# A change to a kernel

A Trainium2 kernel in Tile for eight cores. Each change is traced through the code before it is run; then its result is given, and at the end why.

## The inputs

From the reference program:

~~~python
kernel_name = 'mk_adj_resnorm_d2_adj_r2_eb3365'
~~~

The reference program's inputs, by name, type and shape, before any split over the cores:

~~~text
x: bfloat16 [3072, 128]
adj: bfloat16 [3072, 3072]
L0_gnn_w_h: bfloat16 [384, 128]
L0_gnn_w_hf: bfloat16 [256, 128]
L0_gnn_wq: bfloat16 [2, 128, 128]
L0_gnn_wk: bfloat16 [2, 128, 128]
L0_gnn_wv: bfloat16 [2, 128, 128]
L0_gnn_ffn_w: bfloat16 [2, 128, 128]
L0_gnn_ffn_b: bfloat16 [2, 128]
L1_gnn_W0: bfloat16 [3, 128, 128]
L1_gnn_b0: bfloat16 [128]
L1_gnn_W1: bfloat16 [3, 128, 128]
L1_gnn_b1: bfloat16 [128]
~~~

## The kernel

This version passes the check below.

~~~python
import concourse.bass as bass
from concourse import mybir
from concourse.masks import make_identity
BF = mybir.dt.bfloat16
F32 = mybir.dt.float32
ACT = mybir.ActivationFunctionType
ALU = mybir.AluOpType
R, T, P = 8, 3, 128
GROUPS = [list(range(8))]
ORDER = [(0, 0), (0, 1), (1, 0), (1, 1), (0, 2), (1, 2), (2, 0), (2, 1), (2, 2)]
ORDERED = {mybir.EngineType.PE, mybir.EngineType.Activation, mybir.EngineType.DVE, mybir.EngineType.Pool}
def input_shard_spec():
    return {"adj": (("core_a", "core_b", "hbm"), None)}
def kernel(tc, ins, outs):
    nc = tc.nc
    out = outs[0]
    with (
        tc.sbuf_pool(name="const", bufs=1) as cp,
        tc.sbuf_pool(name="work", bufs=2) as wp,
        tc.psum_pool(name="psum", bufs=2) as pp,
        tc.tile_pool(name="dram", bufs=1, space=bass.MemoryType.DRAM) as dp,
    ):
        Body(tc, nc, ins, out, cp, wp, pp, dp).run()
class Body:
    def __init__(self, tc, nc, ins, out, cp, wp, pp, dp):
        self.tc, self.nc, self.ins, self.out = tc, nc, ins, out
        self.cp, self.wp, self.pp, self.dp = cp, wp, pp, dp
    def c(self, shape, dt, name):
        return self.cp.tile(shape, dt, name=name, tag=name)
    def w(self, shape, dt, name, bufs=2):
        return self.wp.tile(shape, dt, name=name, tag=name, bufs=bufs)
    def bank(self, k, shape, dt, name):
        self.nps = getattr(self, "nps", 0) + 1
        return self.pp.tile(shape, dt, name=f"{name}_{self.nps}", tag=f"ps{self.nps}", bufs=1, offset=2048 * k)
    def big(self, shape, dt, name):
        self.kb = (getattr(self, "kb", -1) + 1) % len(self.slots)
        return self.bank(2 * self.slots[self.kb], shape, dt, name)
    def rot(self, shape, dt, name):
        self.kr = (getattr(self, "kr", -1) + 1) % len(self.rots)
        return self.bank(self.rots[self.kr], shape, dt, name)
    def att_ps(self, shape, dt, name):
        return self.bank(6, shape, dt, name)
    def misc(self, shape, dt, name="misc"):
        self.kmm = (getattr(self, "kmm", -1) + 1) % len(self.miscs)
        return self.bank(self.miscs[self.kmm], shape, dt, name)
    def m1(self, shape, dt, name):
        if self.late:
            self.km = 13 - getattr(self, "km", 6)
            return self.bank(self.km, shape, dt, name)
        return self.misc(shape, dt, name)
    def warm(self, n, rhs, lhs=None):
        ps = self.att_ps([P, 512], F32, "warm")
        for _ in range(n):
            self.nc.tensor.matmul(ps[:, :rhs.shape[-1]], rhs[:, :P] if lhs is None else lhs, rhs, start=True, stop=True)
    def load(self):
        nc, ins = self.nc, self.ins
        self.A = [self.c([P, 3072], BF, f"A{c}") for c in range(T)]
        adj = ins["adj"][:, :].rearrange("(p t) j -> p t j", t=T)
        self.xall = self.c([P, R, T, P], BF, "xall")
        x = ins["x"][:, :].rearrange("(r p t) f -> p r (t f)", r=R, t=T)
        xv = self.xall[:].rearrange("p r t f -> p r (t f)")
        sy, ac = nc.sync, nc.scalar
        for h, q in enumerate((sy, ac)):
            q.dma_start(out=xv[:, h * 4:(h + 1) * 4], in_=x[:, h * 4:(h + 1) * 4])
        self.wh = self.c([P, 3, P], BF, "wh")
        ac.dma_start(out=self.wh[:], in_=ins["L0_gnn_w_h"][:, :].rearrange("(i p) f -> p i f", p=P))
        self.whf = self.c([P, 2, P], BF, "whf")
        ac.dma_start(out=self.whf[:], in_=ins["L0_gnn_w_hf"][:, :].rearrange("(i p) f -> p i f", p=P))
        for h in range(2):
            sy.dma_start(out=self.A[0][:, h * 1536:(h + 1) * 1536], in_=adj[:, 0, h * 1536:(h + 1) * 1536])
        self.nat = {}
        sy.dma_start(out=self.A[1][:], in_=adj[:, 1, :])
        for n in ("wk", "wv", "wq", "ffn_w"):
            self.nat[n] = self.c([P, 2, P], BF, "nat_" + n)
            if n == "ffn_w":
                sy.dma_start(out=self.A[2][:], in_=adj[:, 2, :])
            sy.dma_start(out=self.nat[n][:], in_=ins["L0_gnn_" + n][:, :, :].rearrange("b o f -> o b f"))
        self.fb = self.c([1, 2, P], BF, "fb")
        sy.dma_start(out=self.fb[:], in_=ins["L0_gnn_ffn_b"][:, :].rearrange("(o b) f -> o b f", o=1))
        self.W = {}
        for l in range(2):
            self.W[l] = self.c([P, 3, P], BF, f"W{l}")
            sy.dma_start(out=self.W[l][:], in_=ins[f"L1_gnn_W{l}"][:, :, :].rearrange("k f o -> f k o"))
        self.bb = self.c([1, P], BF, "bb")
        sy.dma_start(out=self.bb[:], in_=ins["L1_gnn_b0"][:].rearrange("(o f) -> o f", o=1))
        sy.dma_start(out=self.b1[0:1, :], in_=ins["L1_gnn_b1"][:].rearrange("(o f) -> o f", o=1))
    def consts(self):
        nc = self.nc
        self.idb = self.c([P, P], BF, "idb")
        self.idf = self.c([P, P], F32, "idf")
        make_identity(nc, self.idb[:])
        make_identity(nc, self.idf[:])
        self.wz = self.c([P, P], BF, "wz")
        nc.vector.memset(self.wz[:], 0.5)
        self.mhalf = self.c([P, 1], F32, "mhalf")
        nc.vector.memset(self.mhalf[:], -0.5)
        self.mone = self.c([P, 1], F32, "mone")
        nc.vector.memset(self.mone[:], -1.0)
        self.xe = self.c([P, P + 1], F32, "xe")
        nc.vector.memset(self.xe[:, P:], (1e-6 * P) ** 0.5)
        self.ones = self.c([2, P], BF, "ones")
        nc.vector.memset(self.ones[:], 1.0)
        iot = self.c([P, 24], mybir.dt.int32, "iot")
        nc.gpsimd.iota(iot[:], pattern=[[1, 24]], base=0, channel_multiplier=0)
        self.iota = self.c([P, 24], F32, "iota")
        nc.gpsimd.tensor_copy(self.iota[:], iot[:])
        self.st = [self.c([P, 9], F32, f"st{i}") for i in range(2 * T)]
        for st in self.st:
            nc.gpsimd.memset(st[:, 6:8], 0.0)
            nc.gpsimd.memset(st[:, 8:9], 1e-5 * P)
        warm = self.c([P, 1], F32, "warmt")
        nc.scalar.activation(warm[:], self.mhalf[:], ACT.Tanh)
        self.warm(26, self.wz[:])
        pid = nc.scalar.partition_id()
        self.xl = self.c([P, T * P], BF, "xl")
        nc.scalar.copy(
            self.xl[:], self.xall[:].rearrange("p r t f -> p r (t f)")[:, bass.ds(pid, 1), :].rearrange("p o f -> p (o f)")
        )
    def setup(self):
        nc = self.nc
        V, S, PE = nc.vector, nc.scalar, nc.tensor
        G = self.att_ps([P, 512], F32, "G")
        for i in range(24):
            s = self.xall[:, i // 3, i % 3, :]
            PE.matmul(G[:, :P], s, s, start=(i == 0), stop=(i == 23))
        Gf = self.c([P, P], F32, "Gf")
        V.tensor_copy(Gf[:], G[:, :P])
        ps = self.rot([P, 3, P], BF, "xlps")
        for c in range(T):
            PE.transpose(ps[:, c, :], self.xl[:, c * P:(c + 1) * P], self.idb[:])
        xlT = self.c([P, 3, P], BF, "xlT")
        xlTf = self.c([P, 3, P], F32, "xlTf")
        S.copy(xlTf[:], ps[:])
        self.adj_quarter(0, 0)
        self.adj_quarter(0, 1)
        gx = self.rot([P, T * P], F32, "Gx")
        for c in range(T):
            PE.matmul(gx[:, c * P:(c + 1) * P], xlTf[:, c, :], Gf[:], start=True, stop=True)
        cn2 = self.c([P, T], F32, "cn2")
        rcn = self.c([P, T], F32, "rcn")
        for c in range(T):
            junk = self.w([P, P], F32, "junk")
            V.tensor_tensor_reduce(junk[:], gx[:, c * P:(c + 1) * P], self.xl[:, c * P:(c + 1) * P], 1.0, 0.0, ALU.mult, ALU.add, cn2[:, c:c + 1])
        nc.gpsimd.tensor_tensor(rcn[:], cn2[:], self.mhalf[:].to_broadcast([P, T]), ALU.pow)
        S.copy(xlT[:], ps[:])
        self.adj_quarter(0, 2)
        self.adj_quarter(0, 3)
        wps = self.rot([P, 4, P], BF, "wtps")
        for i, src in enumerate((self.whf[:, 0, :], self.whf[:, 1, :], self.wh[:, 1, :], self.wh[:, 2, :])):
            PE.transpose(wps[:, i, :], src, self.idb[:])
        wt = self.c([P, 4, P], BF, "wt")
        V.tensor_copy(wt[:], wps[:])
        self.xlT, self.wt = xlT, wt
        self.gxs = self.c([P, T, P], F32, "gxs")
        for c in range(T):
            S.mul(self.gxs[:, c, :], gx[:, c * P:(c + 1) * P], rcn[:, c:c + 1])
    def attw(self, b):
        nc, V = self.nc, self.nc.vector
        ps = self.rot([P, 3, P], BF, f"wt_{b}")
        for i, n in enumerate(("wk", "wv", "wq")):
            nc.tensor.transpose(ps[:, i, :], self.nat[n][:, b, :], self.idb[:])
        wqd = self.c([P, 2, 2, 64], BF, f"wqd{b}")
        wkd = self.c([P, 2, 2, 64], BF, f"wkd{b}")
        wv = self.c([P, P], BF, f"wv{b}")
        hd = [ps[:, i, :].rearrange("p (h d) -> p h d", h=2) for i in (0, 2)]
        for d in range(2):
            V.tensor_copy(wkd[:, :, d, :], hd[0])
        V.tensor_copy(wv[:], ps[:, 1, :])
        for d in range(2):
            V.tensor_copy(wqd[:, :, d, :], hd[1])
        self.wqd.append(wqd)
        self.wkd.append(wkd)
        self.wv.append(wv)
    def ffw(self):
        ps = self.rot([P, 2, P], BF, "ffps")
        for b in range(2):
            self.nc.tensor.transpose(ps[:, b, :], self.nat["ffn_w"][:, b, :], self.idb[:])
        ff = self.c([P, 2, P], F32, "ff")
        self.nc.vector.tensor_copy(ff[:], ps[:])
        self.ffT = [ff[:, b, :] for b in range(2)]
        yield
        ps = self.rot([P, 2], F32, "bbps")
        self.nc.tensor.matmul(ps[:, 0:1], self.bb[:], self.ones[0:1, 0:1], start=True, stop=True)
        self.nc.tensor.matmul(ps[:, 1:2], self.fb[:, 0, :], self.ones[0:1, 0:1], start=True, stop=True)
        self.b0T = self.c([P, 1], F32, "b0T")
        self.nc.vector.tensor_copy(self.b0T[:], ps[:, 0:1])
        self.nfb = self.c([P, 1], F32, "nfb")
        self.nc.vector.tensor_scalar(self.nfb[:], ps[:, 1:2], -1.0, None, ALU.mult)
        yield
        ps = self.rot([P, P], F32, "fbps")
        self.nc.tensor.matmul(ps[:], self.ones[0:1, :], self.fb[:, 1, :], start=True, stop=True)
        self.fbb = self.c([P, P], F32, "fbb")
        self.nfbb = self.c([P, P], F32, "nfbb")
        self.nc.vector.tensor_copy(self.fbb[:], ps[:])
        self.nc.vector.tensor_scalar(self.nfbb[:], ps[:], -1.0, None, ALU.mult)
        yield
        ctr = self.c([P, P], BF, "ctr")
        self.nc.gpsimd.tensor_scalar(ctr[:], self.idb[:], -1.0 / P, None, ALU.add)
        ps = self.rot([P, P], F32, "W2cps")
        self.nc.tensor.matmul(ps[:], ctr[:], self.W2x[0][:], start=True, stop=True)
        self.W2c = self.c([P, P], BF, "W2c")
        self.nc.vector.tensor_copy(self.W2c[:], ps[:])
        yield
    def adj_quarter(self, c, u):
        nc = self.nc
        A = self.A[c][:].rearrange("q (r p t) -> q r t p", r=R, t=T)
        if u == 0:
            self.adjT.append(self.c([P, R, T, P], BF, f"adjT{c}"))
        ps = self.rot([P, 2 * T, P], BF, "adjps")
        for i in range(2):
            for t in range(T):
                nc.tensor.transpose(ps[:, i * T + t, :], A[:, u * 2 + i, t, :], self.idb[:])
        dst = self.adjT[c][:, u * 2:u * 2 + 2, :, :].rearrange("p r t n -> p (r t) n")
        (nc.vector.tensor_copy if u % 2 and (c, u) != (2, 3) else nc.scalar.copy)(dst, ps[:])
    def y_part(self, c, hook=None):
        nc, PE = self.nc, self.nc.tensor
        Y = self.rot([P, P], F32, "Yps")
        for i in range(24):
            if i == 12 and hook:
                hook()
            if c == 0 and i == 12:
                Wps = self.rot([P, 2 * P], F32, "Wps")
                PE.matmul(Wps[:], self.wh[:, 0, :], self.wt[:, 0:2, :].rearrange("p a b -> p (a b)"), start=True, stop=True)
                self.Wf = self.c([P, 2 * P], F32, "Wf")
                nc.vector.tensor_copy(self.Wf[:], Wps[:])
            PE.matmul(Y[:], self.xall[:, i // T, i % T, :], self.adjT[c][:, i // T, i % T, :], start=(i == 0), stop=False)
        PE.matmul(Y[:], self.gxs[:, c, :], self.idf[:], start=False, stop=True)
        Yf = self.w([P, P], F32, "Yf")
        nc.vector.tensor_copy(Yf[:], Y[:])
        self.Yf[c] = Yf
    def f_part(self, c):
        nc, PE, V = self.nc, self.nc.tensor, self.nc.vector
        f0 = self.rot([P, P], F32, "f0")[:]
        PE.matmul(f0, self.wt[:, 2, :], self.xlT[:, c, :], start=True, stop=False)
        PE.matmul(f0, self.Wf[:, :P], self.Yf[c][:], start=False, stop=True)
        r0 = self.w([P, P], F32, "r0")
        V.tensor_scalar(r0[:], f0, 0.0, None, ALU.max)
        f12 = self.rot([P, 2, P], F32, "f12")
        f1, f2 = f12[:, 0, :], f12[:, 1, :]
        PE.matmul(f2, self.wt[:, 3, :], self.xlT[:, c, :], start=True, stop=True)
        PE.matmul(f1, self.Wf[:, P:], self.Yf[c][:], start=True, stop=True)
        t1 = self.w([P, P], F32, "t1")
        V.tensor_tensor(t1[:], r0[:], f1, ALU.mult)
        xh = self.w([P, P], BF, "xTh", bufs=3)
        V.tensor_tensor(xh[:], t1[:], f2, ALU.add)
        xT = self.c([P, P], F32, f"x0_{c}")
        V.tensor_tensor(xT[:], t1[:], f2, ALU.add)
        self.xT[c], self.xh[c] = xT, xh
    def send(self, dst, src, sem, pat):
        self.nsend += 1
        self.cc.remote_dma_broadcast_einops(dst, src, remote_sem=sem, repeat=pat, local_sem=self.s_loc)
        self.sent.append(src)
    def prepare(self, b, c):
        nc, V = self.nc, self.nc.vector
        xh = self.xh[c]
        kk = self.misc([P, 3 * P], F32, "kk")
        for h in range(2):
            nc.tensor.matmul(kk[:, h * P:(h + 1) * P], self.wkd[b][:, h, :, :].rearrange("p a d -> p (a d)"), xh[:], start=True, stop=True)
        nc.tensor.matmul(kk[:, 2 * P:], xh[:], self.wv[b][:], start=True, stop=True)
        kv = self.c([P, 3 * P], BF, f"kv{b}{c}")
        V.tensor_copy(kv[:], kk[:])
        self.send(self.KV[b][c][:], kv[:, :2 * P], self.s_kv[b][c], "R p f -> S p R f")
        self.cc.wait_inc(self.s_kv[b][c], 16, acquire=[self.KV[b][c][:]])
        self.send(self.VV[b][c][:], kv[:, 2 * P:], self.s_vv[b][c], "R p f -> S p R f")
        self.cc.wait_inc(self.s_vv[b][c], 16, acquire=[self.VV[b][c][:]])
        xlo = self.w([P, P], BF, "xTl")
        V.tensor_tensor(xlo[:], self.xT[c][:], xh[:], ALU.subtract)
        yield
        qps = self.misc([P, 2 * P], F32, "qps")
        for h in range(2):
            w = self.wqd[b][:, h, :, :].rearrange("p a d -> p (a d)")
            nc.tensor.matmul(qps[:, h * P:(h + 1) * P], w, xh[:], start=True, stop=False)
            nc.tensor.matmul(qps[:, h * P:(h + 1) * P], w, xlo[:], start=False, stop=True)
        QQ = self.c([P, 2 * P], BF, f"QQ{b}{c}")
        V.tensor_copy(QQ[:], qps[:])
        V.tensor_tensor(QQ[64:, :], qps[64:, :], QQ[64:, :], ALU.subtract)
        self.QQ[b, c] = QQ
        yield
    def epilogue(self, b, c, att):
        nc, V = self.nc, self.nc.vector
        last = (b, c) == (1, T - 1)
        cp = nc.scalar.copy if last else V.tensor_copy
        af = self.w([P, P], F32, "af")
        cp(af[:], att)
        if b == 0:
            xpb = self.w([P, P], F32, "xpb")
            V.tensor_scalar(xpb[:], self.xT[c][:], self.nfb[:], None, ALU.subtract)
        yield 2 if b else 3
        if last:
            self.km = 6
        ps = self.m1([P, P], F32, "aT")[:]
        nc.tensor.transpose(ps, af[:], self.idf[:])
        if last:
            z = self.m1([P, P], F32, "z")
            nc.tensor.matmul(z[:], self.ones[0:1, :], self.fb[:, b, :], start=True, stop=False)
        aT = self.w([P, P], F32, "aTs")
        cp(aT[:], ps)
        yield 1 if b else 2
        if not last:
            z = self.m1([P, P], F32, "z")
        if b == 0:
            nc.tensor.matmul(z[:], self.ffT[b], aT[:], start=True, stop=True)
            xh = self.w([P, P], BF, "xTh", bufs=3)
            V.scalar_tensor_tensor(xh[:], z[:], self.nfb[:], xpb[:], ALU.max, ALU.add)
            xT = self.c([P, P], F32, f"x1_{c}")
            V.scalar_tensor_tensor(xT[:], z[:], self.nfb[:], xpb[:], ALU.max, ALU.add)
            self.xT[c], self.xh[c] = xT, xh
            yield 2
            for _ in self.prepare(1, c):
                yield 2
            xp = self.m1([P, P], F32, "xn1ps")
            nc.tensor.transpose(xp[:], xT[:], self.idf[:])
            xn = self.c([P, P], F32, f"xn1_{c}")
            if c < T - 1:
                V.tensor_tensor(xn[:], xp[:], self.fbb[:], ALU.add)
            else:
                V.tensor_copy(xn[:], xp[:])
            self.xN[c] = xn
            return
        x = self.xe[:, :P] if last else self.c([P, P], F32, f"x2_{c}")
        zm = self.w([P, P], F32, "zm")
        junk = self.w([P, P], F32, "junk")
        fl2 = self.w([P, 1], F32, "fl2")
        rfl = self.w([P, 1], F32, "rfl")
        xb = self.c([P, P], BF, f"xb{c}")
        xn = self.w([P, P], F32, "xn")
        xs = self.c([P, 2 * P], BF, f"xns{c}")
        if last:
            nc.tensor.matmul(z[:], aT[:], self.ffT[b], start=False, stop=True)
            nc.scalar.activation(zm[:], z[:], ACT.Relu)
            nc.gpsimd.tensor_tensor(x[:], zm[:], self.xN[c][:], ALU.add)
            nc.scalar.activation(self.w([P, P + 1], F32, "junke")[:], self.xe[:], ACT.Square, accum_out=fl2[:])
            nc.gpsimd.tensor_tensor(rfl[:], fl2[:], self.mhalf[:], ALU.pow)
            yield 1
            nc.scalar.mul(xn[:], x[:], rfl[:])
        else:
            nc.tensor.matmul(z[:], aT[:], self.ffT[b], start=True, stop=True)
            V.tensor_tensor(zm[:], z[:], self.nfbb[:], ALU.max)
            V.tensor_tensor(x[:], zm[:], self.xN[c][:], ALU.add)
            V.tensor_tensor_reduce(junk[:], x[:], x[:], 1.0, 1e-6 * P, ALU.mult, ALU.add, fl2[:])
            nc.gpsimd.tensor_tensor(rfl[:], fl2[:], self.mhalf[:], ALU.pow)
            yield 3
            V.tensor_scalar(xn[:], x[:], rfl[:], None, ALU.mult)
        nc.gpsimd.tensor_copy(xb[:], x[:])
        yield 1 + c
        ps = self.m1([P, P], F32, "xnT")
        nc.tensor.transpose(ps[:], xn[:], self.idf[:])
        cp(xs[:, :P], ps[:])
        hi, lo = (x[:] for x in self.XN[c])
        self.send(hi, xs[:, :P], self.s_xn[c][0], "R p f -> S p R f")
        if c:
            self.cc.wait_inc(self.s_xn[c][0], 16, acquire=[hi])
        if last:
            yield 1
        V.tensor_tensor(xs[:, P:], ps[:], xs[:, :P], ALU.subtract)
        self.xns[c] = xs
        self.send(lo, xs[:, P:], self.s_xn[c][1], "R p f -> S p R f")
        if c:
            self.cc.wait_inc(self.s_xn[c][1], 16, acquire=[lo])
        else:
            self.cc.wait_inc(self.s_xn[c][1], 32, acquire=[hi, lo])
        self.send(self.XD[c * R * P:(c + 1) * R * P, :].rearrange("(r p) f -> r p f", r=R), xb[:], self.s_xd, "R p f -> S R p f")
        if last:
            self.cc.wait_inc(self.s_xd, 48, acquire=[self.XD[:, :]])
    def advance(self, g):
        d = next(g, None)
        if d is None:
            self.side.remove(g)
        else:
            self.due[g] = self.half + d
    def halfstep(self):
        self.half += 1
        for g in list(self.side):
            if self.due[g] <= self.half:
                self.advance(g)
    def score(self, un):
        nc = self.nc
        b, c, t, u = un
        sc = self.big([P, 4, 2, P], F32, "sc")
        for i in range(4):
            for h in range(2):
                nc.tensor.matmul(sc[:, i, h, :], self.KV[b][t][:, u * 4 + i, h * P:(h + 1) * P], self.QQ[b, c][:, h * P:(h + 1) * P], start=True, stop=True)
        S = self.w([P, 4, 2, P], BF, "S", bufs=4)
        nc.scalar.activation(S[:], sc[:], ACT.Tanh)
        return S
    def av(self, un, S):
        nc = self.nc
        b, c, t, u = un
        if (b, c) not in self.att:
            self.att[b, c] = self.bank(5 + (b + c) % 2, [P, P], F32, "att")
            self.seen[b, c] = 0
        att = self.att[b, c]
        for i in range(4):
            for h in range(2):
                k = self.seen[b, c]
                self.seen[b, c] += 1
                nc.tensor.matmul(
                    att[:, h * 64:(h + 1) * 64], S[:, i, h, :],
                    self.VV[b][t][:, u * 4 + i, h * 64:(h + 1) * 64],
                    start=(k == 0), stop=(k == 47), skip_group_check=True,
                )
        if self.seen[b, c] == 48:
            g = self.epilogue(b, c, att[:])
            self.side.append(g)
            self.advance(g)
    def unit(self):
        un = self.units.pop(0)
        self.pend.append((un, self.score(un)))
        self.halfstep()
        if len(self.pend) > 2:
            self.av(*self.pend.pop(0))
        self.halfstep()
    def fill(self, n, data, k=3):
        ps = self.bank(k, [P, 512], F32, "fill")
        for _ in range(n):
            self.nc.tensor.matmul(ps[:], self.idb[:], data[:, :512], start=True, stop=True)
    def attention(self):
        while len(self.units) > 1:
            self.unit()
        un = self.units.pop(0)
        self.pend.append((un, self.score(un)))
    def cos(self):
        nc, V = self.nc, self.nc.vector
        self.slots = [0, 1, 2]
        self.cand = [self.c([P, T, 8], F32, f"cand{c}") for c in range(T)]
        self.ci = [self.c([P, T, 8], mybir.dt.uint32, f"ci{c}") for c in range(T)]
        self.Zt = [self.c([P, T], F32, f"Zt{c}") for c in range(T)]
        self.kb = 1
        exs = [self.c([P, 1024], BF, f"ex{i}") for i in range(2)]
        def mm(i, ps, *parts):
            c, t = ORDER[i]
            lh, ll = self.xns[c][:, :P], self.xns[c][:, P:]
            hi, lo = self.XN[t]
            for part, u in parts:
                w = slice(u * 4, (u + 1) * 4)
                if part == "hi":
                    nc.tensor.matmul(ps[:, u, :], lh, hi[:, w, :], start=True, stop=False)
                    nc.tensor.matmul(ps[:, u, :], ll, hi[:, w, :], start=False, stop=False)
                else:
                    nc.tensor.matmul(ps[:, u, :], lh, lo[:, w, :], start=False, stop=True)
        def vmax(i, ps):
            c, t = ORDER[i]
            V.max(self.cand[c][:, t, :], ps[:].rearrange("p a b -> p (a b)"))
        def soft(i, ps):
            c, t = ORDER[i]
            nm = self.w([P, 1], F32, "nm")
            nc.scalar.mul(nm[:], self.cand[c][:, t, 0:1], -1.0)
            nc.scalar.activation(exs[i % 2][:], ps[:].rearrange("p a b -> p (a b)"), ACT.Exp, bias=nm[:], scale=1.0, accum_out=self.Zt[c][:, t:t + 1])
        def index(i, ps):
            c, t = ORDER[i]
            V.max_index(self.ci[c][:, t, :], self.cand[c][:, t, :], ps[:].rearrange("p a b -> p (a b)"))
        n = len(ORDER)
        ps = [None] * n
        def scan(i):
            ps[i] = self.big([P, 2, 512], F32, "cosps")
            mm(i, ps[i], ("hi", 0), ("hi", 1), ("lo", 0), ("lo", 1))
        def to(g, mark):
            while next(g) != mark:
                pass
        def zipped(gs, mark):
            gs = list(gs)
            while gs:
                for g in list(gs):
                    if next(g) == mark:
                        gs.remove(g)
        top = {c: self.top3(c) for c in range(T)}
        self.halfstep()
        while self.side:
            self.halfstep()
        scan(0)
        while self.pend:
            self.av(*self.pend.pop(0))
        (tail,) = self.side
        self.late = True
        vmax(0, ps[0])
        ps[1] = self.big([P, 2, 512], F32, "cosps")
        mm(1, ps[1], ("hi", 0))
        self.advance(tail)
        mm(1, ps[1], ("hi", 1), ("lo", 0), ("lo", 1))
        index(0, ps[0])
        self.advance(tail)
        soft(0, ps[0])
        self.advance(tail)
        scan(2)
        vmax(1, ps[1])
        index(1, ps[1])
        self.advance(tail)
        soft(1, ps[1])
        vmax(2, ps[2])
        index(2, ps[2])
        soft(2, ps[2])
        scan(3)
        self.advance(tail)
        vmax(3, ps[3])
        index(3, ps[3])
        soft(3, ps[3])
        g0, g1, g2 = (self.top3(c) for c in range(T))
        scan(4)
        vmax(4, ps[4])
        to(g0, "max")
        index(4, ps[4])
        to(g0, "rank")
        soft(4, ps[4])
        scan(5)
        vmax(5, ps[5])
        to(g0, "pos")
        for _ in range(2):
            next(g0)
        to(g1, "max")
        to(g0, "A")
        index(5, ps[5])
        to(g1, "rank")
        soft(5, ps[5])
        next(g0)
        to(g1, "pos")
        next(g0)
        next(g1)
        next(g1)
        to(g0, "B")
        to(g1, "A")
        scan(6)
        vmax(6, ps[6])
        next(g1)
        next(g0)
        next(g1)
        next(g0)
        to(g1, "B")
        to(g0, "C")
        scan(7)
        vmax(7, ps[7])
        soft(7, ps[7])
        scan(8)
        vmax(8, ps[8])
        next(g1)
        next(g0)
        to(g1, "C")
        index(6, ps[6])
        to(g2, "max")
        to(g0, "S")
        index(7, ps[7])
        soft(6, ps[6])
        to(g0, "D")
        to(g0, "E")
        to(g2, "rank")
        to(g2, "pos")
        index(8, ps[8])
        to(g2, "A")
        next(g1)
        to(g1, "S")
        to(g0, "F")
        soft(8, ps[8])
        self.mid = lambda mark: to(g1, mark)
        self.rest = lambda mark: to(g2, mark)
        self.both = lambda mark: zipped((g0, g1), mark)
    def top3(self, c):
        nc, V = self.nc, self.nc.vector
        cand, Zt = self.cand[c], self.Zt[c]
        cf = cand[:].rearrange("p t e -> p (t e)")
        v8 = self.w([P, 8], F32, "v8")
        V.max(v8[:], cf)
        yield "max"
        nv = self.w([P, 1], F32, "nv")
        nc.scalar.mul(nv[:], v8[:, 0:1], -1.0)
        wt = self.w([P, T], F32, "wtz")
        nc.scalar.activation(wt[:], cand[:, :, 0], ACT.Exp, bias=nv[:], scale=1.0)
        e3 = self.w([P, 3], F32, "e3")
        nc.scalar.activation(e3[:], v8[:, 0:3], ACT.Exp, bias=nv[:], scale=1.0)
        pos = self.w([P, 8], mybir.dt.uint32, "pos")
        V.max_index(pos[:], v8[:], cf)
        yield "rank"
        posf = self.w([P, 3], F32, "posf")
        ofs = self.w([P, 3], mybir.dt.uint32, "ofs")
        if c == T - 1:
            yield "pos"
        V.tensor_copy(posf[:], pos[:, 0:3])
        V.tensor_scalar(ofs[:], pos[:, 0:3], 24, 7, ALU.bitwise_and, ALU.logical_shift_left)
        if c < T - 1:
            yield "pos"
        ci = self.ci[c][:].rearrange("p t e -> p (t e)")
        nb, idxf = [], []
        def pick(k):
            junk = self.w([P, 24], F32, "junk24")
            idxf.append(self.w([P, 1], F32, f"idxf{k}"))
            V.scalar_tensor_tensor(junk[:], self.iota[:], posf[:, k:k + 1], ci, ALU.is_equal, ALU.mult, accum_out=idxf[k][:])
        def gather(k):
            idx = self.w([P, 1], mybir.dt.uint32, f"idx{k}")
            V.tensor_tensor(idx[:], idxf[k][:], ofs[:, k:k + 1], ALU.add)
            g = self.w([P, P], BF, f"nb{k}", bufs=3)
            nc.gpsimd.indirect_dma_start(
                out=g[:], out_offset=None, in_=self.XD[:, :],
                in_offset=bass.IndirectOffsetOnAxis(ap=idx[:], axis=0),
            )
            nb.append(g)
        pick(0)
        yield
        pick(1)
        yield
        gather(0)
        pick(2)
        yield
        gather(1)
        gather(2)
        yield "A"
        Z = self.w([P, 1], F32, "Z")
        jz = self.w([P, T], F32, "jz")
        V.tensor_tensor_reduce(jz[:], wt[:], Zt[:], 1.0, 0.0, ALU.mult, ALU.add, Z[:])
        yield
        rz = self.w([P, 1], F32, "rz")
        V.reciprocal(rz[:], Z[:])
        yield
        nrz = self.w([P, 1], F32, "nrz")
        nc.scalar.mul(nrz[:], rz[:], -1.0)
        cw = self.w([P, 3], F32, "cw")
        cs = self.w([P, 1], F32, "cs")
        nc.scalar.activation(cw[:], e3[:], ACT.Exp, bias=nrz[:], scale=rz[:], accum_out=cs[:])
        yield "B"
        rc = self.w([P, 1], F32, "rc")
        V.reciprocal(rc[:], cs[:])
        yield
        cwn = self.w([P, 3], F32, "cwn")
        V.tensor_scalar(cwn[:], cw[:], rc[:], None, ALU.mult)
        yield
        yield "N"
        dg = self.w([P, 3, P], BF, "dg", bufs=3)
        for k in range(3):
            nc.scalar.mul(dg[:, k, :], self.idb[:], cwn[:, k:k + 1])
        yield "C"
        own = self.bank((6, 7, 6)[c], [P, 3, P], F32, "yps")
        two = self.bank(5, [P, 3, P], F32, "ypsT") if c else own
        y, yT, up = own[:, 0, :], two[:, 1, :], two[:, 2, :]
        xl = self.xl[:, c * P:(c + 1) * P]
        nc.tensor.matmul(y[:], self.idb[:], xl, start=True, stop=False)
        for k in range(3):
            nc.tensor.matmul(y[:], dg[:, k, :], nb[k][:], start=False, stop=(k == 2))
        nc.tensor.matmul(yT[:], xl, self.idb[:], start=True, stop=False)
        for k in range(3):
            nc.tensor.matmul(yT[:], nb[k][:], dg[:, k, :], start=False, stop=(k == 2))
        ys = self.w([P, P], BF, "ysT")
        mv, rs = yield from self.stats(self.st[c], y, lambda: nc.scalar.copy(ys[:], yT[:]))
        yield "S"
        nc.tensor.matmul(up[:], ys[:], self.W2c[:], start=True, stop=True)
        yield "D"
        u = self.c([P, P], BF, f"u0{c}")
        nc.scalar.mul(u[:], up[:], rs[:])
        self.send(self.U[0][c][:], u[:], self.s_u[0][c], "R p f -> S p R f")
        self.cc.wait_inc(self.s_u[0][c], 16, acquire=[self.U[0][c][:]])
        yield "E"
        xb = self.w([P, P], BF, "xcb", bufs=3)
        V.tensor_scalar(xb[:], y[:], mv[:, 0:1], rs[:], ALU.subtract, ALU.mult)
        yield
        x1 = self.c([P, P], F32, f"xr_{c}")
        V.tensor_scalar(x1[:], y[:], mv[:, 0:1], rs[:], ALU.subtract, ALU.mult)
        self.x1[c] = x1
        yield "F"
        ps = self.bank((3, 4, 7)[c], [P, P], BF, "xcT")
        nc.tensor.transpose(ps[:], xb[:], self.idb[:])
        xT = self.c([P, P], BF, f"xcT0{c}")
        nc.scalar.copy(xT[:], ps[:])
        self.xcT[0][c] = xT
        yield "G"
    def stats(self, st, y, also):
        nc, V = self.nc, self.nc.vector
        V.bn_stats(st[:, 0:6], y[:])
        also()
        yield
        mv = self.w([P, 2], F32, "mv", bufs=3)
        V.bn_aggr(mv[:], st[:])
        rs = self.w([P, 1], F32, "rs", bufs=3)
        nc.gpsimd.tensor_tensor(rs[:], mv[:, 1:2], self.mhalf[:], ALU.pow)
        yield
        return mv, rs
    def conv_in(self, l, c, xT):
        nc = self.nc
        self.xcT[l][c] = xT
        up = self.bank((6, 7, 6)[c], [P, P], F32, "ups")
        nc.tensor.matmul(up[:], xT[:], self.W2x[l][:], start=True, stop=True)
        u = self.c([P, P], BF, f"u{l}{c}")
        nc.scalar.copy(u[:], up[:])
        self.send(self.U[l][c][:], u[:], self.s_u[l][c], "R p f -> S p R f")
        self.cc.wait_inc(self.s_u[l][c], 16, acquire=[self.U[l][c][:]])
    def accs(self, base):
        return [dict(ps=self.bank(base + c, [P, P], F32, "acc"), n=0) for c in range(T)]
    def mm(self, a, l, r, last):
        self.nc.tensor.matmul(a["ps"][:], l, r, start=(a["n"] == 0), stop=last)
        a["n"] += 1
    def extra(self, a, pairs):
        for l, r in pairs:
            self.mm(a, l, r, False)
    def parts(self, acc, src, transposed, *order):
        for c, t in order:
            for r in range(R):
                a, s = self.adjT[c][:, r, t, :], src[t][:, r, :]
                l, m = (s, a) if transposed else (a, s)
                self.mm(acc[c], l, m, t == T - 1 and r == R - 1)
    def l1(self):
        nc, V = self.nc, self.nc.vector
        W, U, Y = self.W, self.U, self.Y
        x0, x1 = self.xcT
        def fin_y(l, c, acc):
            y = self.c([P, P], BF, f"yy{l}{c}")
            nc.scalar.copy(y[:], acc[c]["ps"][:])
            self.send(Y[l][c][:], y[:], self.s_y[l][c], "R p f -> S p R f")
            self.cc.wait_inc(self.s_y[l][c], 16, acquire=[Y[l][c][:]])
        def elu(c, acc):
            a = acc[c]["ps"][:]
            e = self.w([P, P], F32, "elu", bufs=3)
            nc.scalar.activation(e[:], a, ACT.Exp, bias=self.b0T[:], scale=1.0)
            e2 = self.w([P, P], F32, "elu2", bufs=3)
            V.tensor_scalar(e2[:], e[:], 1.0, -1.0, ALU.min, ALU.add)
            hT = self.c([P, P], BF, f"xcT1{c}")
            V.scalar_tensor_tensor(hT[:], a, self.b0T[:], e2[:], ALU.add, ALU.max)
            return hT
        def out(c, acc):
            a = acc[c]["ps"][:]
            e = self.w([P, P], F32, "elu", bufs=3)
            nc.scalar.activation(e[:], a, ACT.Exp, bias=self.mone[:], scale=1.0)
            yield
            h = self.w([P, P], F32, "hh", bufs=3)
            V.scalar_tensor_tensor(h[:], e[:], 1.0, a, ALU.min, ALU.max)
            yield
            y = self.w([P, P], F32, "yo", bufs=3)
            V.tensor_tensor(y[:], h[:], self.x1[c][:], ALU.add)
            yield
            st = self.st[T + c]
            V.bn_stats(st[:, 0:6], y[:])
            yield
            mv = self.w([P, 2], F32, "mv3", bufs=3)
            V.bn_aggr(mv[:], st[:])
            rs = self.w([P, 1], F32, "rs3", bufs=3)
            nc.gpsimd.tensor_tensor(rs[:], mv[:, 1:2], self.mhalf[:], ALU.pow)
            yield
            yield
            o = self.c([P, P], BF, f"o{c}")
            V.tensor_scalar(o[:], y[:], mv[:, 0:1], rs[:], ALU.subtract, ALU.mult)
            self.send(self.O[:, :, c, :], o[:], self.s_o[c], "R p f -> S p R f")
            self.cc.wait_inc(self.s_o[c], 16, acquire=[self.O[:, :, c, :]])
            yield
        A = self.accs(0)
        self.parts(A, U[0], False, (0, 0), (1, 0))
        self.mid("D")
        self.fill(3, self.A[0], 4)
        self.parts(A, U[0], False, (2, 0))
        self.fill(4, self.A[0], 4)
        self.rest("B")
        self.rest("N")
        self.mid("E")
        self.rest("C")
        self.rest("S")
        self.mid("F")
        self.rest("D")
        self.rest("E")
        self.parts(A, U[0], False, (0, 1), (1, 1))
        self.both("G")
        self.parts(A, U[0], False, (2, 1))
        for c in (0, 1):
            self.extra(A[c], [(x0[c][:], W[0][:, 1, :])])
        self.rest("F")
        self.parts(A, U[0], False, (0, 2))
        fin_y(0, 0, A)
        self.rest("G")
        self.parts(A, U[0], False, (1, 2))
        fin_y(0, 1, A)
        self.extra(A[2], [(x0[2][:], W[0][:, 1, :])])
        self.parts(A, U[0], False, (2, 2))
        fin_y(0, 2, A)
        B = self.accs(3)
        for c in range(T):
            self.extra(B[c], [(self.W02[0][:], x0[c][:])])
        self.parts(B, Y[0], True, (0, 0), (0, 1), (0, 2))
        h0 = elu(0, B)
        self.parts(B, Y[0], True, (1, 0), (1, 1), (1, 2))
        self.conv_in(1, 0, h0)
        h1 = elu(1, B)
        self.parts(B, Y[0], True, (2, 0), (2, 1), (2, 2))
        self.conv_in(1, 1, h1)
        h2 = elu(2, B)
        C = self.accs(0)
        for c in range(2):
            self.extra(C[c], [(x1[c][:], W[1][:, 1, :])])
        self.parts(C, U[1], False, (0, 0), (1, 0))
        self.conv_in(1, 2, h2)
        self.extra(C[2], [(x1[2][:], W[1][:, 1, :])])
        self.parts(C, U[1], False, (2, 0), (0, 1), (1, 1), (2, 1), (0, 2))
        fin_y(1, 0, C)
        self.parts(C, U[1], False, (1, 2))
        fin_y(1, 1, C)
        self.parts(C, U[1], False, (2, 2))
        fin_y(1, 2, C)
        D = self.accs(3)
        for c in range(T):
            self.extra(D[c], [
                (x1[c][:], self.W02[1][:]), (self.ones[:], self.b1[:]),
            ])
        self.parts(D, Y[1], False, (0, 0), (0, 1), (0, 2))
        g = [out(c, D) for c in range(T)]
        next(g[0])
        self.parts(D, Y[1], False, (1, 0), (1, 1), (1, 2))
        next(g[1])
        self.parts(D, Y[1], False, (2, 0), (2, 1), (2, 2))
        for i in (0, 0, 0, 0, 0, 1, 1, 0, 1, 1, 1, 2, 2, 2, 1):
            next(g[i])
        ov = self.out[:, :].rearrange("(r p t) f -> p r t f", r=R, t=T)
        nc.sync.dma_start(out=ov[:, :, 0:2, :], in_=self.O[:, :, 0:2, :])
        for _ in g[2]:
            pass
        nc.sync.dma_start(out=ov[:, :, 2, :], in_=self.O[:, :, 2, :])
    def run(self):
        nc, tc = self.nc, self.tc
        self.xT, self.xh, self.xN, self.QQ, self.xns, self.x1 = {}, {}, {}, {}, {}, {}
        self.fy, self.Yf, self.att, self.side = {}, {}, {}, []
        self.xcT = [{}, {}]
        self.seen = {}
        self.late = False
        self.due, self.half = {}, 0
        self.miscs = [7, 6]
        self.slots, self.rots = [0, 1], [0, 1, 2, 3, 4, 5]
        self.units = [(b, c, t, u) for b in range(2) for c, t in ORDER for u in range(2)]
        self.pend = []
        self.KV = [[self.c([P, R, 2 * P], BF, f"KV{b}{t}") for t in range(T)] for b in range(2)]
        self.VV = [[self.c([P, R, P], BF, f"VV{b}{t}") for t in range(T)] for b in range(2)]
        self.XN = [[self.c([P, R, P], BF, f"XN{t}{i}") for i in range(2)] for t in range(T)]
        self.XD = self.dp.tile([T * R * P, P], BF, name="XD")
        self.U = [[self.c([P, R, P], BF, f"U{l}{t}") for t in range(T)] for l in range(2)]
        self.Y = [[self.c([P, R, P], BF, f"Y{l}{t}") for t in range(T)] for l in range(2)]
        self.O = self.c([P, R, T, P], BF, "O")
        bufs = [x[:] for b in (*self.KV, *self.VV) for x in b] + [x[:] for g in self.XN for x in g] + [self.XD[:, :]]
        bufs += [x[:] for g in (*self.U, *self.Y) for x in g] + [self.O[:]]
        self.b1 = self.c([2, P], BF, "b1")
        nc.vector.memset(self.b1[:], 1.0)
        self.load()
        with tc.manual_schedule(engines=ORDERED):
            self.consts()
            with tc.collective(replica_groups=GROUPS, shared_outs=bufs, sems=34) as cc:
                self.cc = cc
                s = iter(cc.sems)
                self.s_kv = [[next(s) for _ in range(T)] for _ in range(2)]
                self.s_vv = [[next(s) for _ in range(T)] for _ in range(2)]
                self.s_xn = [(a := next(s), next(s) if t else a) for t in range(T)]
                self.s_xd = next(s)
                self.s_u = [[next(s) for _ in range(T)] for _ in range(2)]
                self.s_y = [[next(s) for _ in range(T)] for _ in range(2)]
                self.s_o = [next(s) for _ in range(T)]
                self.s_loc = next(s)
                self.nsend, self.sent = 0, []
                self.body()
                cc.wait_inc(
                    self.s_loc, self.nsend * nc.gpsimd.remote_dma_broadcast_local_sem_inc,
                    acquire_for_writing=self.sent, block_collective=True,
                )
    def body(self):
        nc = self.nc
        self.adjT, self.wqd, self.wkd, self.wv = [], [], [], []
        self.setup()
        p = [self.prepare(0, c) for c in range(T)]
        self.y_part(0)
        self.adj_quarter(1, 0)
        self.f_part(0)
        self.attw(0)
        self.adj_quarter(1, 1)
        self.adj_quarter(1, 2)
        next(p[0])
        self.adj_quarter(1, 3)
        self.y_part(1)
        self.adj_quarter(2, 0)
        self.f_part(1)
        next(p[0])
        self.adj_quarter(2, 1)
        self.adj_quarter(2, 2)
        next(p[1])
        self.adj_quarter(2, 3)
        self.rots = [4, 5]
        self.unit()
        self.y_part(2, lambda: self.unit())
        self.unit()
        self.rots = [4, 6]
        self.miscs = [7]
        next(p[1])
        self.f_part(2)
        self.rots = [4]
        self.unit()
        self.miscs = [4]
        next(p[2])
        self.miscs = [7]
        self.unit()
        self.W02, self.W2x = [], []
        for l in range(2):
            n = self.c([P, P], BF, f"W02{l}")
            nc.gpsimd.tensor_tensor(n[:], self.W[l][:, 0, :], self.W[l][:, 2, :], ALU.subtract)
            self.W02.append(n)
            n = self.c([P, P], BF, f"W2x{l}")
            nc.gpsimd.tensor_scalar(n[:], self.W[l][:, 2, :], 2.0, None, ALU.mult)
            self.W2x.append(n)
        self.attw(1)
        ff = self.ffw()
        for g in (ff, ff, ff, p[2], ff):
            self.unit()
            next(g)
        self.miscs = [4, 7]
        self.attention()
        self.rots = [4, 5]
        self.cos()
        self.l1()
~~~

## The check

Each version is built for the chip and then run in the instruction-level simulator with its race detector on. The run must end, and the outputs must be finite and agree with the reference within bounds. A version can fail by a data race, a semaphore race, a deadlock, NaN or inf, wrong values, a read of memory that it has not written, or a refusal by the build. The simulator fills memory that was never written with NaN and refuses most reads of bytes that still belong to an earlier tile. Tile gives a tile its slot at its first write; tiles of one tag take their slots in the order in which the code first writes them, while other ready work may be reordered; a deadlock over slots is found when the kernel is built.

## Change 1, to the kernel above

~~~diff
--- before.py
+++ after.py
@@ -164,7 +164,7 @@
         wv = self.c([P, P], BF, f"wv{b}")
         hd = [ps[:, i, :].rearrange("p (h d) -> p h d", h=2) for i in (0, 2)]
         for d in range(2):
-            V.tensor_copy(wkd[:, :, d, :], hd[0])
+            (V.tensor_copy if b else nc.scalar.copy)(wkd[:, :, d, :], hd[0])
         V.tensor_copy(wv[:], ps[:, 1, :])
         for d in range(2):
             V.tensor_copy(wqd[:, :, d, :], hd[1])
@@ -231,13 +231,13 @@
     def f_part(self, c):
         nc, PE, V = self.nc, self.nc.tensor, self.nc.vector
         f0 = self.rot([P, P], F32, "f0")[:]
+        f12 = self.rot([P, 2, P], F32, "f12")
+        f1, f2 = f12[:, 0, :], f12[:, 1, :]
         PE.matmul(f0, self.wt[:, 2, :], self.xlT[:, c, :], start=True, stop=False)
+        PE.matmul(f2, self.wt[:, 3, :], self.xlT[:, c, :], start=True, stop=True)
         PE.matmul(f0, self.Wf[:, :P], self.Yf[c][:], start=False, stop=True)
         r0 = self.w([P, P], F32, "r0")
         V.tensor_scalar(r0[:], f0, 0.0, None, ALU.max)
-        f12 = self.rot([P, 2, P], F32, "f12")
-        f1, f2 = f12[:, 0, :], f12[:, 1, :]
-        PE.matmul(f2, self.wt[:, 3, :], self.xlT[:, c, :], start=True, stop=True)
         PE.matmul(f1, self.Wf[:, P:], self.Yf[c][:], start=True, stop=True)
         t1 = self.w([P, P], F32, "t1")
         V.tensor_tensor(t1[:], r0[:], f1, ALU.mult)
@@ -860,28 +860,30 @@
         self.adj_quarter(1, 2)
         next(p[0])
         self.adj_quarter(1, 3)
+        next(p[0])
         self.y_part(1)
         self.adj_quarter(2, 0)
         self.f_part(1)
-        next(p[0])
+        self.rots = [4, 5]
         self.adj_quarter(2, 1)
+        self.unit()
         self.adj_quarter(2, 2)
         next(p[1])
         self.adj_quarter(2, 3)
-        self.rots = [4, 5]
         self.unit()
+        next(p[1])
+        self.rots = [4]
         self.y_part(2, lambda: self.unit())
-        self.unit()
         self.rots = [4, 6]
         self.miscs = [7]
-        next(p[1])
+        self.unit()
         self.f_part(2)
         self.rots = [4]
+        self.unit()
         self.unit()
         self.miscs = [4]
         next(p[2])
         self.miscs = [7]
-        self.unit()
         self.W02, self.W2x = [], []
         for l in range(2):
             n = self.c([P, P], BF, f"W02{l}")
@@ -892,7 +894,7 @@
             self.W2x.append(n)
         self.attw(1)
         ff = self.ffw()
-        for g in (ff, ff, ff, p[2], ff):
+        for g in (ff, ff, p[2], ff, ff):
             self.unit()
             next(g)
         self.miscs = [4, 7]
~~~

### Trace

1. The hunks in order.
 - `attw`: for b=0 the two `wkd` copies move from DVE to ACT. They read the `wt_0` PSUM tile.
 - `f_part`: `f12` is allocated right after `f0`, and the `f2` matmul moves between the two `f0` matmuls.
 - `body`: the second `next(p[0])` precedes `y_part(1)`. `rots=[4,5]` is set earlier. Units 1 and 2 interleave with `adj_quarter(2,1..3)`. The second `next(p[1])` comes before `y_part(2)`, which now runs with `rots=[4]`. Six units precede `attw(1)` instead of five.
 - Loop: p[2] moves from fourth to third place.

2. Is the new ACT copy legal? `nc` is bound in `attw`, and source and destination are both [128,2,64] bf16. The Trainium skill's PSUM page lets ScalarE read any dtype at element alignment, and the output is SBUF. Could ACT and DVE touch that bank at once, which the same page calls a collision? `V.tensor_copy(wv[:], ps[:, 1, :])` reads the same tile, and Tile serializes two engines on one bank within a tensor. Closed.

3. `f_part` accumulation: does `f2` with `start=True` clear bits of the open `f0` group? That needs one shared bank, so `rot` is run by hand.
 - setup: xlps 0, adj 1 and 2, Gx 3, adj 4 and 5, wtps 0.
 - y_part(0): Y 1, Wps 2. adj(1,0): 3. f_part(0): f0 4, f12 5. attw(0): 0. adj(1,1..3): 1, 2, 3.
 - y_part(1): 4. adj(2,0): 5. f_part(1): f0 0, f12 1.
 - rots=[4,5], kr=1: adj(2,1) 4, adj(2,2) 5, adj(2,3) 4.
 - rots=[4]: Y 4, kr=0. rots=[4,6]: f0 6, f12 4.

 All three pairs differ: 4/5, 0/1, 6/4. Inside `f12`, `f2` is complete before `f1` starts; the clear removes bits, not data, so `f2` keeps its values.

4. Do score tiles find their banks free? Each `sc` is 4096 bytes, two banks, with slots [0,1]. Unit 1 takes banks 0-1, last held by f_part(1)'s f0 and f12; their DVE reads end with `xT` before unit 1. Unit 2 takes banks 2-3, last adj(1,2) and adj(1,3), both copied out. Unit 3 returns to banks 0-1 after unit 1's Tanh.

5. Does an att tile meet a live rot tile in bank 5? `len(self.pend) > 2` first holds at unit 3, inside the y_part(2) hook at i=12; there `att[0,0]` opens in bank 5. The last rot tile there is adj(2,2), copied out earlier. Y sits in bank 4 because of `rots = [4]`, so the open Y group and att's first `start` are in different banks. Had [4,5] remained, kr=0 would have sent Y to 5; the new line prevents that.

6. Bank 6: p[1]'s second part now runs under miscs=[7,6]. Sequence: kk(p0) 7, qps(p0) 6, kk(p1) 7, qps(p1) 6. f_part(2)'s f0 takes 6 next, after QQ's copy and subtract. `att[0,1]` opens in 6 when unit 5 reaches `av`, at unit 7, after f0's read into `r0`. No overlap.

7. Are a unit's operands written first?
 - Unit 1 (0,0): QQ[0,0] from the second p[0] step, KV[0][0] from the first.
 - Unit 3 (0,1): KV[0][1], sent by p[1]'s first step before unit 2.
 - Unit 5 (1,0): QQ[0,1], before y_part(2).
 - Unit 9 (0,2): KV[0][2], sent after unit 6.
 - Unit 13 (2,0): QQ[0,2], written after unit 9.

 The p[0] step needs `wqd[0]`, appended by attw(0). The send order p0, p1, p2 is unchanged and, as listed above, each of these units stands after the send of the KV it reads, so no core waits on a message placed later in its own order.

8. Tail: kk(p2) in bank 4 follows f12's last read; attw(1) and `ffps` follow in bank 4; qps(p2) uses 7. The loop covers units 7-11. (0,0) completes with unit 10, whose `av` runs at unit 12, so `nfb`, made after unit 8, exists. `W2c` follows unit 11 with W2x ready. `miscs=[4,7]` is set before unit 12's epilogue.

9. Pools: `xTl` has 2 buffers; p[2] reuses p[0]'s slot after p[0]'s last read. `xTh` holds three, one per f_part. `S` has 4 against three pending. Unit 1's Tanh now stands before adj(2,2)'s copy on ACT; its inputs depend only on earlier instructions.

10. Weighing: no fault found. The riskiest access is the opening of `att[0,0]` in bank 5 while Y accumulates, closed by `self.rots = [4]` before `y_part(2, ...)`. The forecast is a pass.

Verdict before the run: it passes the check (chance of passing: 90 in 100).

### Result

The version passed the check.

## Why change 1 passed

A near version deadlocked:

~~~text
concourse.bass_interp.DeadlockException: Deadlock detected!
Tile att_34_594 (needed by I-595, InstMatmult from kernel.py::397) is waiting for a slot of tag 'ps34' of pool 'psum' (bufs=1); live tiles on the bytes of that tag's free slots: Yps_32_570.
If tiles on the same bytes must be live at the same time, give one of them other bytes, for example with offset= or a larger ring window.
Core 0, ins I-596, InstMatmult from kernel.py::397 deadlocked waiting for instruction I-595, InstMatmult from kernel.py::397 to start in instruction I-596
Core 0, ins I-597, InstMatmult from kernel.py::397 deadlocked waiting for instruction I-596, InstMatmult from kernel.py::397 to start in instruction I-597
[cut]
~~~

From that version to this one:

~~~diff
--- before.py
+++ after.py
@@ -873,4 +873,5 @@
         self.unit()
         next(p[1])
+        self.rots = [4]
         self.y_part(2, lambda: self.unit())
         self.rots = [4, 6]
~~~

The riskiest place is unit 3, called through the hook of `y_part(2, lambda: self.unit())` at `i == 12`, while the Y accumulation (24 matmuls in the loop and one more with `gxs`) is open. At that unit `len(self.pend) > 2` first holds, so `av` opens `att[0,0]` at bank 5 + (0+0)%2 = 5. Y must be elsewhere.

After `f_part(1)` `kr` is 1. Under `rots = [4, 5]` the three adjacency quarters take 4, 5, 4 and leave `kr` at 0. `self.rots = [4]` then gives (0+1)%1 = 0, bank 4.

The near version differs only by that line. There (0+1)%2 = 1 puts Y in bank 5. Its message says `att_34_594` waits for a slot of tag `ps34` while `Yps_32_570` is live on those bytes. Y is released only after its later matmuls and its copy to `Yf`. PE is in `ORDERED` under `manual_schedule`, so those matmuls stand behind the waiting att matmul, and the cycle closes.

The deciding rule comes from the message and the code: a tile on bytes of a live tile waits for its release, and an ordered queue cannot pass the waiter. The original kernel also ran the hook under `[4, 5]`, but only one unit preceded it, so the hook's unit was the second and opened no att tile.

On a chip. No chip run of this version is shown, and a pass in the simulator leaves that open.

The trace in hindsight. The forecast was right. Step 5 decided it: it placed Y in bank 4, att in bank 5, and named `self.rots = [4]` as what keeps them apart, with the correct counterfactual that `kr=0` "would have sent Y to 5". It did not spell out that the outcome would be a slot deadlock; the near version's run supplies that.

Recounted: the rot sequence through f12, six units before `attw(1)`, units 7 to 11 in the loop, the bank 6 opening at unit 7, and (0,0) ending at unit 12. 

The pass settles, for the checker, the doubts over the ACT copies, the moved `f2` matmul and the earlier score tiles.

To carry over. When attention units are moved ahead of an accumulation that calls a unit midway, recount which unit first opens a fixed-bank tile and which bank the rotating allocator gives the open accumulator; on one ordered queue, sharing those bytes deadlocks.
